# A change to a kernel

A Trainium2 kernel in raw Bass. Each change is traced through the code before it is run; then its result is given, and at the end why.

## The inputs

From the reference program:

~~~python
kernel_name = 'mk_xattn_ffn_d2_seqx_r4_3a98b7'
~~~

The reference program's inputs, by name, type and shape:

~~~text
x: float32 [4, 512, 512]
ctx_2048: float32 [4, 512, 512]
mask_BxS2_bk0: bool [4, 512]
L0_ffn_gate_w: float32 [1408, 512]
L0_ffn_up_w: float32 [1408, 512]
L0_ffn_down_w: float32 [512, 1408]
L0_ffn_gate_s: float32 [1408]
L0_ffn_up_s: float32 [1408]
L0_ffn_down_s: float32 [512]
L1_ffn_w_gate: float32 [2048, 512]
L1_ffn_w_up: float32 [2048, 512]
L1_ffn_w_down: float32 [512, 2048]
~~~

## The kernel

This version passes the check below. Parts that the changes do not touch are left out, as marked.

~~~python
import concourse.bass as bass
from concourse import mybir
from contextlib import ExitStack
T, D, B, S2 = 2048, 512, 4, 512
I0, I1 = 1408, 2048
P = 128
NT = T // P
TPB = NT // B
KD = D // P
C0, C1 = I0 // P, I1 // P
PAIRS = NT // 2
FP8_MAX, ACT_FLOOR, W_FLOOR = 448.0, 1e-4, 1e-6
# ... lines 13 to 21 left out
def fused_blocks(nc, x, ctx_t, ctx_n, mask, gate_t, up_t, down_t, gate_s, up_s, down_s,
                 wg_t, wu_t, wd_t, had512, had128, eye, half, out):
    fp32, bf16, fp16 = mybir.dt.float32, mybir.dt.bfloat16, mybir.dt.float16
# ... lines 25 to 27 left out
    AX = mybir.AxisListType
    RMAX, RADD = bass.bass_isa.ReduceOp.max, bass.bass_isa.ReduceOp.add
    with ExitStack() as ctx:
        def sb(name, shape, dt=fp32):
            return ctx.enter_context(nc.sbuf_tensor(name, shape, dt))
        def sem(name):
            return ctx.enter_context(nc.semaphore(name))
        X = sb("X", [P, NT, D])
        H512 = sb("H512", [P, KD, D], fp16)
        H128 = sb("H128", [P, P])
        I32 = sb("I32", [P, P])
        I16 = sb("I16", [P, P], fp16)
        mhalf = sb("mhalf", [P, 1])
        bn, mv, carrier, ve, rstd = {}, {}, {}, {}, {}
        for r in ("a", "b"):
            bn[r], mv[r], carrier[r] = sb("bn_" + r, [P, 2, 6]), sb("mv_" + r, [P, 2, 2]), sb("carrier_" + r, [P, 2])
            ve[r], rstd[r] = sb("ve_" + r, [P, 2, 1]), sb("rstd_" + r, [P, 2, 1])
        room = {"a": "a", "b": "b", "c": "a", "d": "b"}
        gs = sb("gs", [P, C0])
        us = sb("us", [P, C0])
        ds_bc = sb("ds_bc", [P, D])
        one_bf = sb("one_bf", [1, P], bf16)
        ones = sb("ones", [16, P])
        one_f = ones[0:1, :]
# ... lines 52 to 58 stand in the diff
        thr = sb("thr", [P, 3])
        nthr = sb("nthr", [P, 3])
        cmx = sb("cmx", [P, B, 16])
        cmx_top = sb("cmx_top", [16, B])
        cmx_diag = sb("cmx_diag", [16, B, 16])
        cinv = sb("cinv", [P, B, 16])
        csd = sb("csd", [P, B, 16])
        KB = 256
        arena = sb("arena", [P, 161 * KB])
        def cut(kb, words, dt=fp32):
            a = arena[:, int(kb * KB):int(kb * KB) + words]
            return a if dt == fp32 else a.bitcast(dt)
        gW = cut(0, 2816, fp16).rearrange("p (k i) -> p k i", k=KD)
        uW = cut(11, 2816, fp16).rearrange("p (k i) -> p k i", k=KD)
        dW = cut(22, 2816, fp16).rearrange("p (c n) -> p c n", c=C0)
# ... lines 74 to 89 stand in the diff
        xlT = cut(60, 1024, fp16).rearrange("p (k m) -> p k m", k=KD)
        b_xn = [cut(64 + 2 * t, 512) for t in range(4)]
        b_sil = [cut(72 + 2 * u, 256) for u in range(2)]
# ... lines 93 to 100 left out
        ctxs = cut(96, 16384).rearrange("p (e t k m) -> p e t k m", e=B, t=2, k=KD)
# ... lines 102 to 111 left out
        yrh = yr.bitcast(fp16).rearrange("p (c m t) -> p c m t", m=P, t=2)
# ... lines 113 to 116 left out
        d_xh = cut(20, 256, fp16).rearrange("p (k m) -> p k m", k=KD)
        d_xl = cut(21, 256, fp16).rearrange("p (k m) -> p k m", k=KD)
        d_r = cut(22, 512)
        drh = d_r.bitcast(fp16).rearrange("p (k m t) -> p k m t", m=P, t=2)
# ... lines 121 to 126 stand in the diff
        ps = ctx.enter_context(nc.psum_tensor("ps", [P, 8, 512], fp32))
        def bank(i):
            return ps[:, i, :]
        def bank4(i):
            return ps[:, i, :].rearrange("p (k m) -> p k m", k=4)
        x_in = [sem(f"x_in{e}") for e in range(B)]
        x0_in = [sem("x_in_tile0"), sem("x_in_tile1")]
        cT0_in = [sem(f"cT_in0_{b}") for b in range(KD)]
        cT_in, const_in, row_in, had_in = [sem(f"cT_in{e}") for e in range(B)], sem("const_in"), sem("row_in"), sem("had_in")
        c_round, c_pround = sem("c_round"), sem("c_pool_round")
        gu_in, dn_in = sem("gate_up_in"), sem("down_in")
        w1a_in = [sem("w1a_in0"), sem("w1a_in1")]
# ... lines 139 to 154 stand in the diff
        c_xn_r, c_tp, c_xT_r, c_sc, c_neg, c_p_r, c_ptp, c_pT_r, c_ro, c_norm, c_add = (
            sem("c_" + n) for n in ("xn_ready", "transposed", "xT_ready", "scores", "neg_max", "probs", "probs_transposed", "pT_ready", "readout", "norm", "added"))
        d_xn_r, d_tp, d_xh_r, d_xl_r, d_f, d_fsm, d_fr, d_qtp, d_qT_r, d_gu, d_sil_r, d_h_r = (
            sem("d_" + n) for n in ("xn_ready", "transposed", "xh_ready", "xl_ready", "fwht", "front_smalls", "front_rounded", "q_transposed", "qT_ready", "gate_up", "silu", "hidden"))
        d_bf0, d_bfp, d_bfl = sem("d_butterfly_first"), sem("d_butterfly_pool"), sem("d_butterfly_last_tile")
        d_htp, d_hT_r, d_y, d_Y_r, d_ysm, d_yr, d_yqtp, d_yqT_r, d_dn, d_add = (
            sem("d_" + n) for n in ("h_transposed", "hT_ready", "y_product", "Y_ready", "y_smalls", "y_rounded", "yq_transposed", "yqT_ready", "down", "added"))
        out_done = sem("out_done")
        x_v = x.rearrange("(t p) d -> p t d", p=P)
        out_v = out.rearrange("(t p) d -> p t d", p=P)
        def tile_of(t, j):
            return t[:, bass.ds(j, 1), :].rearrange("p a d -> p (a d)")
        def wait(eng, s, v):
            if not isinstance(v, int) or v > 0:
                eng.wait_ge(s, v)
        def tiles(eng, body, lead, lag, start=None, stop=None):
            first = lag + 2 + lag % 2
            end = NT - lead - (NT - lead) % 2
            for k in range(-lead if start is None else start, first):
                body(k, k % 2)
            with eng.Fori(first // 2, end // 2) as pair:
                for u in range(2):
                    body(2 * pair + u, u)
            for k in range(end, NT + lag if stop is None else stop):
                body(k, k % 2)
        def blocks(t, e):
# ... lines 181 to 186 stand in the diff
            return n % 2 + (0 if at(j, NT - 2) or at(j, NT - 1) else 6)
        def yq_bank(j, n):
            return n + (2 if at(j, NT - 3) or at(j, NT - 2) or at(j, NT - 1) else 6)
# ... lines 190 to 198 left out
        w1_src = [w.rearrange("(k p) i -> p k i", p=P) for w in (wg_t, wu_t)] + [wd_t.rearrange("(c p) n -> p c n", p=P)]
        def w1_chunk(n):
            if n < 8:
                return w1_src[n // 4][:, n % 4, :]
            return w1_src[2][:, 4 * (n - 8):4 * (n - 8) + 4, :]
        @block.sync
# ... lines 205 to 211 stand in the diff
            sp.dma_start(X[:, 0, :], x_v[:, 0, :]).then_inc(x0_in[0], 16)
            for dst, src in ((mhalf[:, :], half), (I32[:, :], eye)):
                sp.dma_start(dst, src).then_inc(const_in, 16)
            sp.dma_start(X[:, 1, :], x_v[:, 1, :]).then_inc(x0_in[1], 16)
            sp.dma_start(ctxT[:, 0, 3, :], ctx_t[0][3 * P:4 * P, :]).then_inc(cT0_in[3], 16)
            sp.dma_start(X[:, 2:4, :], x_v[:, 2:4, :]).then_inc(x_in[0], 16)
            for dst, src in ((gs[:, :], gate_s), (us[:, :], up_s), (ds_row[:, :], down_s), (cut(156, 512).bitcast(i32)[0:1, :], mask)):
                sp.dma_start(dst, src).then_inc(row_in, 16)
            sp.wait_ge(gu_in, 32)
            ctx_load(1)
            x_load(1)
            for dst, src in ((H128[:, :], had128), (H512[:, :, :], had512.rearrange("(k p) m -> p k m", p=P))):
                sp.dma_start(dst, src).then_inc(had_in, 16)
# ... lines 225 to 250 stand in the diff
                    sp.wait_ge(w1_done, n - 1)
                sp.dma_start(w1raw[n % 2], w1_chunk(n)).then_inc(w1_in[n % 2], 16)
            for j in range(NT):
                sp.wait_ge(d_add, j + 1)
                sp.dma_start(out_v[:, j, :], X[:, j, :]).then_inc(out_done, 16)
            sp.wait_ge(out_done, 16 * NT)
        @block.gpsimd
        def _(pool):
            def root(g, j, u):
                r = room[g]
                pool.wait_ge(st_step[g], 4 * j + 4)
# ... lines 262 to 278 stand in the diff
            for dst, src, done in ((gW, gate_t.rearrange("(k p) i -> p k i", p=P), gu_in),
                                   (uW, up_t.rearrange("(k p) i -> p k i", p=P), gu_in),
                                   (dW, down_t.rearrange("(c p) n -> p c n", p=P), dn_in)):
# ... lines 282 to 284 left out
            root("a", 2, 0)
            root("b", 0, 0)
            root("b", 1, 1)
# ... lines 288 to 296 stand in the diff
                    root("a", n0 + 2, 0)
                if g % 2 == 0 and e < B:
# ... lines 299 to 306 stand in the diff
            def first_tile_subtract(s):
                if s == 0:
                    pool.wait_ge(d_bf0, 2)
# ... lines 310 to 313 left out
                nc.gpsimd.tensor_tensor(b[:, :, 1, :], a[:, :, 0, :], a[:, :, 1, :], ALU.subtract).then_inc(d_bfp, 1)
            def pool_stages(j, u):
                pool.wait_ge(d_bf0, 2 * j + 2)
                for s, (src, dst) in enumerate(((HB, HA[u]), (HA[u], HD), (HD, HC[u]))):
# ... lines 318 to 324 left out
                    nc.gpsimd.tensor_tensor(b[:, :, 0, :], a[:, :, 0, :], a[:, :, 1, :], ALU.add).then_inc(d_bfp, 1)
                    nc.gpsimd.tensor_tensor(b[:, :, 1, :], a[:, :, 0, :], a[:, :, 1, :], ALU.subtract).then_inc(d_bfp, 1)
            def d_body(k, u):
# ... lines 328 to 334 left out
                elif on(k - 1):
                    pool_stages(k - 1, 1 - u)
            tiles(pool, d_body, 2, 1, stop=NT)
        def half_bank(i):
            return ps[:, i, :].bitcast(fp16).rearrange("p (c m) -> p c m", c=8)
        qT_bank = ps[:, 4, 0:256].bitcast(fp16).rearrange("p (k m) -> p k m", k=KD)
        @block.scalar
        def _(act):
# ... lines 343 to 362 stand in the diff
                wait(act, a_round, 4 * j - 4)
# ... lines 364 to 387 stand in the diff
                wait(act, b_gu, C0 * (j // 2 - 1))
                nc.scalar.activation(xhT[:, :, at:at + P], bank4(2 + j % 2), ACT.Copy).then_inc(b_xh_r, 1)
            def b_silu(g, c):
# ... lines 391 to 393 left out
                nc.scalar.activation(b_sil[n % 2], bank(n % 2)[:, 0:2 * P], ACT.Silu, scale=gs[:, c:c + 1]).then_inc(b_sil_r, 1)
            def b_high(g, c):
# ... lines 396 to 398 left out
                    wait(act, b_dn, 2 * g - 2)
                nc.scalar.activation(hh[:, c, at:at + 2 * P], b_h[n % 2], ACT.Copy).then_inc(b_hh_r, 1)
            def b_group(g):
# ... lines 402 to 438 stand in the diff
            context_scaled(0, 1)
            a_scale(0)
# ... lines 441 to 456 stand in the diff
            act.wait_ge(row_in, 64)
            for g in range(PAIRS):
                b_group(g)
            def c_body(k, u):
                w = 1 - u
                if on(k + 1):
                    act.wait_ge(c_tp, k + 2)
                    wait(act, c_sc, k)
                    nc.scalar.activation(c_xT[w], bank4(w), ACT.Copy).then_inc(c_xT_r, 1)
                if on(k - 1):
                    act.wait_ge(c_ptp, k)
                    wait(act, c_ro, k - 2)
                    nc.scalar.activation(c_pT[w], bank4(4 + w), ACT.Copy).then_inc(c_pT_r, 1)
                if at(k, NT - 2):
                    d_high(0)
                if on(k):
# ... lines 473 to 475 left out
                    nc.scalar.activation(c_p[u], bank(2 + u), ACT.Exp, bias=c_sm[:, u, 1:2], scale=SM_SCALE,
                                         accum_out=c_sm[:, u, 2:3]).then_inc(c_p_r, 1)
# ... lines 478 to 481 left out
            def d_high(j):
                act.wait_ge(d_tp, j + 1)
                wait(act, d_f, j)
                nc.scalar.activation(d_xh, bank4(front_bank(j, 0)), ACT.Copy).then_inc(d_xh_r, 1)
            def d_round(j, w):
                act.wait_ge(d_fsm, 6 * j + 6)
                wait(act, d_qtp, j)
                nc.scalar.activation(d_r, bank(front_bank(j, 1)), ACT.Copy, bias=ROUND_HALF,
                                     scale=f_sm[:, w, 3:4]).then_inc(d_fr, 1)
            def d_turned(j, w):
                act.wait_ge(d_qtp, j + 1)
                wait(act, d_gu, 4 * j - 4)
                nc.scalar.activation(d_qT[w], qT_bank, ACT.Copy, bias=-HALF_OFFSET).then_inc(d_qT_r, 1)
            tiles(act, c_body, 1, 1)
            def d_silu(k, u, n):
# ... lines 497 to 499 left out
                nc.scalar.activation(d_sil[n % 2], bank(2 * (n % 2)), ACT.Silu, scale=f_sm[:, u, 4:5]).then_inc(d_sil_r, 1)
            def y_round(j, u, i):
# ... lines 502 to 504 left out
                nc.scalar.activation(yr[:, 1024 * i:1024 * i + 1024], Y[:, 1024 * i:1024 * i + 1024], ACT.Copy,
                                     bias=ROUND_HALF, scale=y_sm[:, u, 7:8]).then_inc(d_yr, 1)
# ... lines 507 to 601 left out
        def _(dve):
            V = nc.vector
            def stats(g, j, u):
# ... lines 605 to 607 left out
                V.bn_stats(bn[r][:, u, :], tile_of(X, j)).then_inc(s, 1)
# ... lines 609 to 612 left out
                V.tensor_scalar(ve[r][:, u, :], mv[r][:, u, 1:2], LN_EPS, None, ALU.add).then_inc(s, 1)
            def norm(g, j, u, dst, ready):
                r = room[g]
                dve.wait_ge(st_rstd[g], j + 1)
                V.tensor_scalar(dst, tile_of(X, j), mv[r][:, u, 0:1], rstd[r][:, u, :], ALU.subtract, ALU.mult).then_inc(ready, 1)
            def first_context_max(b):
                dve.wait_ge(cT0_in[b], 16)
                V.tensor_reduce(cmx[:, 0, 4 * b:4 * b + 4], ctxT[:, 0, b, :].rearrange("p (n m) -> p n m", m=P), AX.X, ALU.max,
                                apply_absolute_value=True).then_inc(c_amax0, 1)
            def context_max(e):
                dve.wait_ge(cT_in[e], 16)
# ... lines 624 to 649 stand in the diff
                else:
                    dve.wait_ge(x_in[j // 4], 16)
                stats("a", j, j % 2)
# ... lines 653 to 659 stand in the diff
                dve.wait_ge(a_xn_r, j + 1)
                V.tensor_reduce(a, a_xn[u].rearrange("p (b m) -> p b m", m=P), AX.X, ALU.max,
                                apply_absolute_value=True).then_inc(a_smalls, 1)
                dve.wait_ge(a_smalls, n + 1)
                V.tensor_scalar(back, a, ACT_FLOOR, 1.0 / FP8_MAX, ALU.max, ALU.mult).then_inc(a_smalls, 1)
                dve.wait_ge(a_smalls, n + 2)
                V.reciprocal(to8, back).then_inc(a_smalls, 1)
            def a_rounding(j):
                u, n = j % 2, 4 * j
                dve.wait_ge(a_v_r, 4 * j + 4)
                wait(dve, a_round, n)
                V.tensor_scalar(a_pow.bitcast(i32), a_v[u].bitcast(i32), EXPONENT, None, ALU.bitwise_and).then_inc(a_round, 1)
                dve.wait_ge(a_round, n + 1)
                V.tensor_scalar(a_grid, a_pow, E4M3_LEAST, ROUND_E4M3, ALU.max, ALU.mult).then_inc(a_round, 1)
# ... lines 674 to 684 stand in the diff
            def b_norm(j):
                wait(dve, b_tp, j - 3)
                norm("b", j, j % 2, b_xn[j % 4], b_xn_r)
            def b_low(j):
                at = j % 4 * P
                dve.wait_ge(b_xh_r, j + 1)
                V.tensor_tensor(xlT[:, :, at:at + P], bank4(2 + j % 2), xhT[:, :, at:at + P], ALU.subtract).then_inc(b_xl_r, 1)
            V.memset(ones[:, :], 1.0).then_inc(ones_r, 1)
            V.memset(one_bf[:, :], 1.0).then_inc(ones_r, 1)
            a_stats(0)
            a_stats(1)
# ... lines 696 to 698 left out
            V.tensor_copy(I16[:, :], I32[:, :]).then_inc(eye16, 1)
            context_top(0)
# ... lines 701 to 705 left out
            context_rounding(0, 0, 0)
            a_rounding(0)
            context_grid(0, 2)
            context_rounding(0, 2, 2)
# ... lines 710 to 719 stand in the diff
            b_low(0)
            b_norm(1)
            b_low(1)
            def mask_rows():
                dve.wait_ge(row_in, 64)
# ... lines 725 to 731 stand in the diff
                dve.wait_ge(prep, 3)
                V.tensor_scalar(thr[:, :], wscale[:, :], 0.5, None, ALU.mult).then_inc(prep, 1)
                V.tensor_scalar(nthr[:, :], wscale[:, :], -0.5, None, ALU.mult).then_inc(prep, 1)
            def b_hidden(g, c):
# ... lines 736 to 738 left out
                V.scalar_tensor_tensor(b_h[n % 2], bank(n % 2)[:, 2 * P:4 * P], us[:, c:c + 1], b_sil[n % 2],
                                       ALU.mult, ALU.mult).then_inc(b_h_r, 1)
            def h_low(g, c):
# ... lines 742 to 745 left out
                V.tensor_tensor(hl[:, c, at:at + 2 * P], b_h[n % 2], hh[:, c, at:at + 2 * P], ALU.subtract).then_inc(b_hl_r, 1)
            def round_weights(n, u, i):
# ... lines 748 to 751 left out
                V.scalar_tensor_tensor(W1[:, bass.ds(n, 1), :].rearrange("p a w -> p (a w)"), w1raw[u], thr[:, bass.ds(i, 1)],
                                       b_mark[u], ALU.is_gt, ALU.subtract).then_inc(w1_done, 1)
            def b_down(j):
# ... lines 755 to 757 left out
                V.tensor_tensor(b_tmp[t % 2], bank(6 + t % 2), ds_bc[:, :], ALU.mult).then_inc(b_scaled, 1)
                dve.wait_ge(b_scaled, j + 1)
                V.tensor_tensor(tile_of(X, j), tile_of(X, j), b_tmp[t % 2], ALU.add).then_inc(b_add, 1)
            def b_group(g):
                n0, n1, more = 2 * g + 2, 2 * g + 3, g + 1 < PAIRS
                e = g // 2 + 1
                ahead = g % 2 == 0 and e < B
                for c in range(C0):
                    if c == 0 and g:
                        b_down(2 * g - 1)
                    b_hidden(g, c)
                    if c >= 1:
                        h_low(g, c - 1)
# ... lines 771 to 799 stand in the diff
                    a_residual(n1)
                    b_stats(n1)
                    if n0 + 2 < NT:
                        a_stats(n0 + 2)
                    b_norm(n1)
                    if n0 + 2 < NT:
                        a_norm(n0 + 2)
                    if g == 0:
                        dve.wait_ge(ds_r, 1)
                    b_low(n0)
                    b_down(2 * g)
                    b_low(n1)
                    if ahead:
# ... lines 813 to 816 left out
            def c_body(k, u):
# ... lines 818 to 822 left out
                if on(k - 1):
# ... lines 824 to 828 left out
                    V.tensor_tensor(c_sm[:, w, 4:5], c_sm[:, w, 3:4], valid[:, bass.ds(e, 1)], ALU.mult).then_inc(c_norm, 1)
# ... lines 830 to 838 left out
                if on(k):
                    dve.wait_ge(c_sc, k + 1)
                    wait(dve, c_p_r, k - 1)
                    V.tensor_reduce(c_sm[:, u, 0:1], bank(2 + u), AX.X, ALU.max, negate=True).then_inc(c_neg, 1)
                    dve.wait_ge(c_neg, 2 * k + 1)
                    V.tensor_scalar(c_sm[:, u, 1:2], c_sm[:, u, 0:1], SM_SCALE, None, ALU.mult).then_inc(c_neg, 1)
# ... lines 845 to 1005 left out
        def _(pe):
            M = nc.tensor.matmul
            def transposes(dst, src, eye_sb, done):
                for b in range(KD):
# ... lines 1010 to 1041 stand in the diff
                wait(pe, b_h_r, n - 1)
                for i, W in enumerate((gW, uW)):
                    for b in range(KD):
                        for part in (xhT, xlT):
                            last = M(bank(n % 2)[:, 2 * P * i:2 * P * i + 2 * P], W[:, b, c * P:c * P + P], part[:, b, at:at + 2 * P],
                                     start=(b == 0 and part is xhT), stop=(b == KD - 1 and part is xlT))
                last.then_inc(b_gu, 1)
# ... lines 1049 to 1054 stand in the diff
                    for part in (hh, hl):
                        last = M(bank(6 + j % 2), part[:, c, at:at + P], dW[:, c, :],
                                 start=(c == 0 and part is hh), stop=(c == C0 - 1 and part is hl))
                last.then_inc(b_dn, 1)
            def b_group(g):
                n0, n1, more = 2 * g + 2, 2 * g + 3, g + 1 < PAIRS
                e = g // 2 + 1
                ahead = g % 2 == 0 and e < B
                pe.wait_ge(b_xl_r, 2 * g + 2)
# ... lines 1064 to 1080 stand in the diff
                        M(bank(2)[:, 0:B], one_f, vrow[:, :], start=True, stop=True).then_inc(valid_ps, 1)
                if g == 0:
                    pe.wait_ge(dn_in, 16)
                    pe.wait_ge(ds_r, 1)
                b_down(2 * g)
                if more:
                    b_turn(n0)
                    b_turn(n1)
# ... lines 1089 to 1091 left out
            def c_body(k, u):
# ... lines 1093 to 1101 left out
                if on(k):
# ... lines 1103 to 1107 left out
                    for b in range(KD):
                        last = M(bank(2 + u), c_xT[u][:, b, :],
                                 ctxs[:, bass.ds(B - 1 - e, 1), 0, b, :].rearrange("p a m -> p (a m)"), start=False, stop=(b == KD - 1))
                    last.then_inc(c_sc, 1)
# ... lines 1112 to 1119 left out
                if on(k - 1):
# ... lines 1121 to 1123 left out
                    for b in range(KD):
                        last = M(bank(6 + w), c_pT[w][:, b, :],
                                 ctxs[:, bass.ds(B - 1 - e, 1), 1, b, :].rearrange("p a m -> p (a m)"), start=(b == 0), stop=(b == KD - 1))
                    last.then_inc(c_ro, 1)
# ... lines 1128 to 1131 left out
            def d_front(j):
# ... lines 1133 to 1136 left out
                for b in range(KD):
                    for part in (d_xh, d_xl):
                        last = M(bank(front_bank(j, 1)), part[:, b, :], H512[:, b, :],
                                 start=(b == 0 and part is d_xh), stop=(b == KD - 1 and part is d_xl))
                last.then_inc(d_f, 1)
            def q_turn(j):
                pe.wait_ge(d_fr, j + 1)
                for b in range(KD):
                    last = nc.tensor.transpose(qT_bank[:, b, :], drh[:, b, :, 0], I16[:, :])
                last.then_inc(d_qtp, 1)
            def gate_up(k, u, n):
# ... lines 1148 to 1150 left out
                for i, W in enumerate((Wg, Wu)):
                    for b in range(KD):
                        last = M(bank(2 * (n % 2) + i), d_qT[u][:, b, :], W[:, b, D * n:D * n + D],
# ... lines 1154 to 1192 left out
            def h_last_bits(j, n):
# ... lines 1194 to 1201 left out
                for b in range(4):
                    last = M(bank(y_bank(j, n))[:, b * P:b * P + P], hT[:, 4 * n + b, :], H128[:, :], start=True, stop=True)
                last.then_inc(d_y, 1)
            def yq_turn(j):
# ... lines 1206 to 1209 left out
                for n in range(2):
                    pe.wait_ge(d_yr, 2 * j + n + 1 if not at(j, NT - 1) else 2 * j + 2 * n + 2)
                    for b in range(8):
                        last = nc.tensor.transpose(half_bank(yq_bank(j, n))[:, b, :], yrh[:, 8 * n + b, :, 0], I16[:, :])
                    last.then_inc(d_yqtp, 1)
            def down(j):
                if at(j, NT - 2) or at(j, NT - 1):
                    pe.wait_ge(d_add, j - 1)
                for c in range(C1):
                    if c % 8 == 0:
                        pe.wait_ge(d_yqT_r, 2 * j + c // 8 + 1)
                    last = M(bank(down_bank(j)), yqT[:, c, :], Wd[:, c, :], start=(c == 0), stop=(c == C1 - 1))
# ... lines 1222 to 1327 left out
~~~

## The check

Each version is built for the chip and then run in the instruction-level simulator with its race detector on. The run must end, and the outputs must be finite and agree with the reference within bounds. A version can fail by a data race, a semaphore race, a deadlock, NaN or inf, wrong values, a read of memory that it has not written, or a refusal by the build. The simulator fills memory that was never written with NaN and refuses most reads of bytes that still belong to an earlier tile.

## Change 1, to the kernel above

~~~diff
--- before.py
+++ after.py
@@ -52,7 +52,7 @@
         mbias = sb("mbias", [1, B * S2], bf16)
         vrow = sb("vrow", [1, B])
         valid = sb("valid", [P, B])
-        wabs = sb("wabs", [P, 3, NT])
+        wabs = sb("wabs", [P, 3, 8])
         wsum = sb("wsum", [P, 3])
         wtot = sb("wtot", [P, 3])
         wscale = sb("wscale", [P, 3])
@@ -74,16 +74,17 @@
         mrow = cut(156, 512).bitcast(u8)[0:1, :]
         ds_row = cut(158, 512)[0:1, :]
         ctxT = cut(96, 4096).rearrange("p (e k m) -> p e k m", e=2, k=KD)
-        wdq = cut(112, 4096).rearrange("p (e k m) -> p e k m", e=2, k=KD)
+        wq = cut(112, 2048, fp16).rearrange("p (e k m) -> p e k m", e=2, k=KD)
+        ctxv = cut(120, 2048).rearrange("p (k m) -> p k m", k=KD)
         a_xn = [cut(128 + 2 * u, 512) for u in range(2)]
         a_v = [cut(132 + 2 * u, 512) for u in range(2)]
         a_pow = cut(136, 512)
         a_grid = cut(138, 512)
         a_t = cut(140, 512)
-        a_q = [cut(142 + 2 * u, 512) for u in range(2)]
-        a_xdq = [cut(146 + 2 * u, 512) for u in range(2)]
-        a_xT = [cut(150 + 2 * u, 512).rearrange("p (k m) -> p k m", k=KD) for u in range(2)]
-        w1a = [cut(84 + 6 * u, 1536).rearrange("p (w m) -> p w m", w=3) for u in range(2)]
+        a_q = [cut(142 + u, 256, fp16) for u in range(2)]
+        a_r = cut(144, 2048).rearrange("p (k m) -> p k m", k=KD)
+        a_xT = [cut(152 + u, 256, fp16).rearrange("p (k m) -> p k m", k=KD) for u in range(2)]
+        w1a = [cut(84 + 4 * u, 1024).rearrange("p (a m) -> p a m", a=2) for u in range(2)]
         hh = cut(34, 2816, fp16).rearrange("p (c m) -> p c m", c=C0)
         hl = cut(45, 2816, fp16).rearrange("p (c m) -> p c m", c=C0)
         xhT = cut(56, 1024, fp16).rearrange("p (k m) -> p k m", k=KD)
@@ -121,6 +122,7 @@
         d_qT = [cut(24 + u, 256, bf16).rearrange("p (k m) -> p k m", k=KD) for u in range(2)]
         d_sil = [cut(26 + 2 * u, 512) for u in range(2)]
         a_sm = sb("a_sm", [P, 2, 3, KD])
+        a_coef = sb("a_coef", [P, 2, 16])
         c_sm = sb("c_sm", [P, 2, 6])
         f_sm = sb("f_sm", [P, 2, 8])
         y_sm = sb("y_sm", [P, 2, 12])
@@ -139,16 +141,16 @@
         w1a_done = sem("w1a_done")
         w1_in = [sem("w1_in0"), sem("w1_in1")]
         w1_mark, w1_done = sem("w1_mark"), sem("w1_done")
-        prep, ones_r, mask_r, wdq_r, eye16 = (
-            sem(n) for n in ("prep", "ones_ready", "mask_ready", "wdq_ready", "eye16"))
+        prep, ones_r, mask_r, eye16 = (
+            sem(n) for n in ("prep", "ones_ready", "mask_ready", "eye16"))
         ds_ps, ds_r, valid_ps, valid_r = sem("ds_ps"), sem("ds_ready"), sem("valid_ps"), sem("valid_ready")
         c_amax0, c_amax, c_turned, c_top, c_all, c_small, c_scaled, c_grid = (
             sem("c_" + n) for n in ("amax0", "amax", "max_turned", "max_top", "all", "small", "scaled", "grid"))
         st_step, st_rstd = {}, {}
         for g in "abcd":
             st_step[g], st_rstd[g] = sem(g + "_stat"), sem(g + "_rstd")
-        a_xn_r, a_smalls, a_v_r, a_round, a_xdq_r, a_tp, a_xT_r, a_mm, a_add = (
-            sem("a_" + n) for n in ("xn_ready", "smalls", "v_ready", "rounding", "xdq_ready", "transposed", "xT_ready", "product", "added"))
+        a_xn_r, a_smalls, a_v_r, a_round, a_coef_r, a_tp, a_xT_r, a_mm, a_sc, a_two, a_sum, a_add = (
+            sem("a_" + n) for n in ("xn_ready", "smalls", "v_ready", "rounding", "coef_ready", "transposed", "xT_ready", "product", "scaled", "two_scaled", "summed", "added"))
         b_xn_r, b_tp, b_xh_r, b_xl_r, b_gu, b_sil_r, b_h_r, b_hh_r, b_hl_r, b_dn, b_scaled, b_add = (
             sem("b_" + n) for n in ("xn_ready", "transposed", "xh_ready", "xl_ready", "gate_up", "silu", "hidden", "hid_hi", "hid_lo", "down", "scaled", "added"))
         ctx2_in = sem("ctx2_in")
@@ -181,6 +183,22 @@
             return t[:, e, :, :].rearrange("p k (n m) -> p (k n) m", m=P)
         def spread(t, e):
             return t[:, e, :].unsqueeze(2).to_broadcast([P, 16, P])
+        def on_act(j):
+            return 2 if j < 2 else 4
+        def scaled(j):
+            return 4 * max(j - 2, 0) + 2 * min(j, 2)
+        def a_bank(j, b):
+            return (((2, 3, 5, 6), (0, 1, 7, 5))[j] if j < 2 else ((2, 3, 5, 7), (6, 2, 3, 5))[j % 2])[b]
+        def context_ready(eng, e, b):
+            if e == 0:
+                s, v = (c_pround, 2) if b == 1 else (c_round, 2 * b + 2 if b == 0 else 2 * b)
+            else:
+                s, v = (c_pround, 4 * e + 2 * b) if b < 2 else (c_round, 4 * e + 2 * b)
+            eng.wait_ge(s, v)
+        def context_used(eng, e):
+            eng.wait_ge(c_pround, 4 * e + 2)
+            eng.wait_ge(c_round, 4 * e + 6)
+        turn_half = ps[:, 4, 0:256].bitcast(fp16).rearrange("p (k m) -> p k m", k=KD)
         def at(k, n):
             return isinstance(k, int) and k == n
         def turn_bank(j, n):
@@ -205,7 +223,7 @@
         def _(sp):
             def ctx_load(e):
                 if e >= 2:
-                    sp.wait_ge(wdq_r, KD * (e - 1))
+                    context_used(sp, e - 2)
                 sp.dma_start(ctxT[:, e % 2, :, :], ctx_t[e].rearrange("(k p) m -> p k m", p=P)).then_inc(cT_in[e], 16)
             def x_load(e):
                 sp.dma_start(X[:, TPB * e:TPB * e + TPB, :], x_v[:, TPB * e:TPB * e + TPB, :]).then_inc(x_in[e], 16)
@@ -225,26 +243,29 @@
             x_load(2)
             x_load(3)
             def w1a_load(k):
+                i, m = k // 8, k % 8
                 if k >= 2:
-                    sp.wait_ge(w1a_done, 3 * (k - 1))
-                for i in range(2):
-                    sp.dma_start(w1a[k % 2][:, i, :], w1_src[i][:, k // 4, D * (k % 4):D * (k % 4) + D]).then_inc(w1a_in[k % 2], 16)
-                sp.dma_start(w1a[k % 2][:, 2, :], w1_src[2][:, k, :]).then_inc(w1a_in[k % 2], 16)
-            for k in range(NT):
+                    sp.wait_ge(w1a_done, k - 1)
+                part = w1_src[2][:, 2 * m:2 * m + 2, :] if i == 2 else (
+                    w1_src[i][:, m // 2, 1024 * (m % 2):1024 * (m % 2) + 1024].rearrange("p (a n) -> p a n", a=2))
+                sp.dma_start(w1a[k % 2], part).then_inc(w1a_in[k % 2], 16)
+            for k in range(18):
                 if k == 2:
                     ctx_load(2)
-                elif k == 8:
+                elif k == 9:
                     ctx_load(3)
                 w1a_load(k)
             sp.wait_ge(mask_r, 2)
             sp.wait_ge(ds_ps, 1)
             sp.wait_ge(a_add, NT)
             for e in range(B):
+                for k in range(18 + 2 * e, min(20 + 2 * e, 24)):
+                    w1a_load(k)
                 if e:
                     sp.wait_ge(ctx2_in, 32 * e)
                 for t, src in enumerate((ctx_t, ctx_n)):
                     sp.dma_start(ctxs[:, B - 1 - e, t, :, :], src[e].rearrange("(k p) m -> p k m", p=P)).then_inc(ctx2_in, 16)
-            sp.wait_ge(w1a_done, 3 * NT)
+            sp.wait_ge(w1a_done, 24)
             sp.wait_ge(b_add, NT)
             for n in range(12):
                 if n >= 2:
@@ -262,17 +283,10 @@
                 nc.gpsimd.tensor_tensor(rstd[r][:, u, :], ve[r][:, u, :], mhalf[:, :], ALU.pow).then_inc(st_rstd[g], 1)
             def context_add(e, b):
                 pool.wait_ge(c_grid, 8 * e + (8 if e else 2 * b + 2))
-                nc.gpsimd.tensor_tensor(wdq[:, e % 2, b, :], wdq[:, e % 2, b, :], ctxT[:, e % 2, b, :], ALU.add).then_inc(c_pround, 1)
+                nc.gpsimd.tensor_tensor(ctxv[:, b, :], ctxv[:, b, :], ctxT[:, e % 2, b, :], ALU.add).then_inc(c_pround, 1)
             def context_subtract(e, b, n):
                 pool.wait_ge(c_pround, n)
-                nc.gpsimd.tensor_tensor(wdq[:, e % 2, b, :], wdq[:, e % 2, b, :], ctxT[:, e % 2, b, :], ALU.subtract).then_inc(c_pround, 1)
-            def context_back(e, b):
-                if b < 2:
-                    pool.wait_ge(c_pround, 4 * e + 2 * b)
-                else:
-                    pool.wait_ge(c_round, 4 * e + 2 * b)
-                part = wdq[:, e % 2, b, :].rearrange("p (n m) -> p n m", m=P)
-                nc.gpsimd.tensor_tensor(part, part, spread(csd, e)[:, 4 * b:4 * b + 4, :], ALU.mult).then_inc(wdq_r, 1)
+                nc.gpsimd.tensor_tensor(wq[:, e % 2, b, :], ctxv[:, b, :], ctxT[:, e % 2, b, :], ALU.subtract).then_inc(c_pround, 1)
             pool.wait_ge(const_in, 32)
             root("a", 0, 0)
             root("a", 1, 1)
@@ -288,9 +302,6 @@
             for g in range(PAIRS - 1):
                 n0, n1, e = 2 * g + 2, 2 * g + 3, g // 2 + 1
                 root("a", n1, 1)
-                if g % 2 == 1 and e < B:
-                    context_back(e, 2)
-                    context_back(e, 3)
                 root("b", n0, 0)
                 root("b", n1, 1)
                 if n0 + 2 < NT:
@@ -299,8 +310,6 @@
                     for b in range(2):
                         context_add(e, b)
                         context_subtract(e, b, 4 * e - 1 + 2 * b)
-                    context_back(e, 0)
-                    context_back(e, 1)
             pool.wait_ge(prep, 1)
             nc.gpsimd.partition_all_reduce(wtot[:, :], wsum[:, :], P, RADD).then_inc(prep, 1)
             tiles(pool, lambda k, u: on(k) and root("c", k, u), 0, 0)
@@ -343,20 +352,12 @@
             def context_scaled(e, b):
                 act.wait_ge(c_small, 2 * e + 2)
                 if b == 0:
-                    wait(act, a_mm, 4 * e - 4)
+                    if e:
+                        context_used(act, e - 1)
                 for n in range(4):
-                    last = nc.scalar.activation(wdq[:, e % 2, b, n * P:n * P + P], ctxT[:, e % 2, b, n * P:n * P + P], ACT.Copy,
+                    last = nc.scalar.activation(ctxv[:, b, n * P:n * P + P], ctxT[:, e % 2, b, n * P:n * P + P], ACT.Copy,
                                                 scale=cinv[:, e, 4 * b + n:4 * b + n + 1])
                 last.then_inc(c_scaled, 1)
-            def first_context_back(b):
-                if b == 1:
-                    act.wait_ge(c_pround, 2)
-                else:
-                    act.wait_ge(c_round, 2 * b + 2 if b == 0 else 2 * b)
-                for n in range(4):
-                    last = nc.scalar.activation(wdq[:, 0, b, n * P:n * P + P], wdq[:, 0, b, n * P:n * P + P], ACT.Copy,
-                                                scale=csd[:, 0, 4 * b + n:4 * b + n + 1])
-                last.then_inc(wdq_r, 1)
             def a_scale(j):
                 u = j % 2
                 act.wait_ge(a_smalls, 3 * j + 3)
@@ -364,24 +365,21 @@
                 for b in range(KD):
                     nc.scalar.activation(a_v[u][:, b * P:b * P + P], a_xn[u][:, b * P:b * P + P], ACT.Copy,
                                          scale=a_sm[:, u, 2, b:b + 1]).then_inc(a_v_r, 1)
-            def a_back(j):
-                u = j % 2
-                act.wait_ge(a_round, 4 * j + 4)
-                wait(act, a_tp, j - 1)
-                for b in range(KD):
-                    nc.scalar.activation(a_xdq[u][:, b * P:b * P + P], a_q[u][:, b * P:b * P + P], ACT.Copy,
-                                         scale=a_sm[:, u, 1, b:b + 1]).then_inc(a_xdq_r, 1)
             def a_evac(j):
                 act.wait_ge(a_tp, j + 1)
-                wait(act, a_mm, j - 1)
-                nc.scalar.activation(a_xT[j % 2], bank4(4), ACT.Copy).then_inc(a_xT_r, 1)
+                wait(act, a_mm, 4 * j - 4)
+                nc.scalar.activation(a_xT[j % 2], turn_half, ACT.Copy).then_inc(a_xT_r, 1)
+            def a_scaled_back(j, b):
+                act.wait_ge(a_mm, 4 * j + b + 1)
+                act.wait_ge(a_coef_r, j + 1)
+                wait(act, a_add, j)
+                for n in range(4):
+                    last = nc.scalar.activation(a_r[:, b, n * P:n * P + P], bank(a_bank(j, b))[:, n * P:n * P + P], ACT.Copy,
+                                                scale=a_coef[:, j % 2, 4 * b + n:4 * b + n + 1])
+                last.then_inc(a_sc, 1)
             def weight_sums(k):
-                if k >= NT:
-                    return
-                act.wait_ge(w1a_in[k % 2], 48 * (k // 2) + 48)
-                for i in range(3):
-                    nc.scalar.activation(w1a[k % 2][:, i, :], w1a[k % 2][:, i, :], ACT.Abs,
-                                         accum_out=wabs[:, i, k:k + 1]).then_inc(w1a_done, 1)
+                act.wait_ge(w1a_in[k % 2], 16 * (k // 2) + 16)
+                nc.scalar.activation(w1a[k % 2], w1a[k % 2], ACT.Abs, accum_out=wabs[:, k // 8, k % 8:k % 8 + 1]).then_inc(w1a_done, 1)
             def b_evac(j):
                 at = j % 4 * P
                 act.wait_ge(b_tp, j + 1)
@@ -402,37 +400,44 @@
                 n0, n1, more = 2 * g + 2, 2 * g + 3, g + 1 < PAIRS
                 e = g // 2 + 1
                 ahead = g % 2 == 0 and e < B
-                sums = (0, 0, 3, 5, 8, 10, 13, 16)
                 for c in range(C0):
                     b_silu(g, c)
                     if c >= 1:
                         b_high(g, c - 1)
                     if more:
-                        if c == 2:
-                            a_back(n0)
-                        if c == 4:
+                        if c == 3:
                             a_evac(n0)
                             a_scale(n1)
                         if c == 7:
-                            a_back(n1)
-                        if c == 8:
                             a_evac(n1)
-                        if c in (0, 6, 9):
-                            k = sums[g] + (0, 6, 9).index(c)
-                            if k < sums[g + 1]:
-                                weight_sums(k)
-                    elif c == 6:
-                        act.wait_ge(valid_ps, 1)
-                        nc.scalar.activation(valid[:, :], bank(2)[:, 0:B], ACT.Copy).then_inc(valid_r, 1)
+                        if 4 <= c <= 6:
+                            a_scaled_back(n0, c - 4)
+                        if c == 7:
+                            a_scaled_back(n0, 3)
+                        if c >= 8:
+                            a_scaled_back(n1, c - 8)
+                    else:
+                        if c == 6:
+                            act.wait_ge(valid_ps, 1)
+                            nc.scalar.activation(valid[:, :], bank(2)[:, 0:B], ACT.Copy).then_inc(valid_r, 1)
+                        if 1 <= c <= 6:
+                            weight_sums(17 + c)
                 b_high(g, C0 - 1)
                 if more:
+                    a_scaled_back(n1, 3)
                     if ahead:
                         for b in range(KD):
                             context_scaled(e, b)
                     if n0 + 2 < NT:
                         a_scale(n0 + 2)
+                    if not ahead:
+                        for k in range(3 * g - 3, 3 * g):
+                            weight_sums(k)
                     b_evac(n0)
                     b_evac(n1)
+                    if ahead and g:
+                        for k in range(3 * g - 3, 3 * g):
+                            weight_sums(k)
             for b in range(KD - 1):
                 act.dma_start(ctxT[:, 0, b, :], ctx_t[0][b * P:b * P + P, :]).then_inc(cT0_in[b], 16)
             context_scaled(0, 0)
@@ -441,16 +446,14 @@
             context_scaled(0, 2)
             context_scaled(0, 3)
             a_scale(1)
-            first_context_back(0)
-            a_back(0)
-            first_context_back(1)
             a_evac(0)
-            first_context_back(2)
-            a_back(1)
-            first_context_back(3)
             act.wait_ge(ds_ps, 1)
             nc.scalar.activation(ds_bc[:, :], bank(7), ACT.Copy).then_inc(ds_r, 1)
             a_evac(1)
+            a_scaled_back(0, 2)
+            a_scaled_back(0, 3)
+            a_scaled_back(1, 2)
+            a_scaled_back(1, 3)
             a_scale(2)
             b_evac(0)
             b_evac(1)
@@ -624,26 +627,26 @@
                 V.tensor_reduce(cmx[:, e, :], blocks(ctxT, e % 2), AX.X, ALU.max, apply_absolute_value=True).then_inc(c_amax, 1)
             def context_top(e):
                 dve.wait_ge(c_turned, e + 1)
-                V.tensor_reduce(cmx_top[:, e:e + 1], ps[0:16, 2, 0:P], AX.X, ALU.max).then_inc(c_top, 1)
+                V.tensor_reduce(cmx_top[:, e:e + 1], ps[0:16, 6, 0:P], AX.X, ALU.max).then_inc(c_top, 1)
                 dve.wait_ge(c_top, 2 * e + 1)
                 V.tensor_scalar(cmx_diag[:, e, :], I32[0:16, 0:16], cmx_top[:, e:e + 1], None, ALU.mult).then_inc(c_top, 1)
             def context_scales(e):
                 dve.wait_ge(c_all, e + 1)
-                V.tensor_scalar(csd[:, e, :], ps[:, 2, 256:272], W_FLOOR, 1.0 / FP8_MAX, ALU.max, ALU.mult).then_inc(c_small, 1)
+                V.tensor_scalar(csd[:, e, :], ps[:, 6, 256:272], W_FLOOR, 1.0 / FP8_MAX, ALU.max, ALU.mult).then_inc(c_small, 1)
                 dve.wait_ge(c_small, 2 * e + 1)
                 V.reciprocal(cinv[:, e, :], csd[:, e, :]).then_inc(c_small, 1)
             def context_grid(e, b):
-                w, grid = wdq[:, e % 2, b, :], ctxT[:, e % 2, b, :]
+                w, grid = ctxv[:, b, :], ctxT[:, e % 2, b, :]
                 dve.wait_ge(c_scaled, 4 * e + b + 1)
                 V.tensor_scalar(grid.bitcast(i32), w.bitcast(i32), EXPONENT, None, ALU.bitwise_and).then_inc(c_grid, 1)
                 dve.wait_ge(c_grid, 8 * e + 2 * b + 1)
                 V.tensor_scalar(grid, grid, E4M3_LEAST, ROUND_E4M3, ALU.max, ALU.mult).then_inc(c_grid, 1)
             def context_rounding(e, b, n):
-                w, grid = wdq[:, e % 2, b, :], ctxT[:, e % 2, b, :]
+                w, grid = ctxv[:, b, :], ctxT[:, e % 2, b, :]
                 dve.wait_ge(c_grid, 8 * e + 2 * b + 2)
                 V.tensor_tensor(w, w, grid, ALU.add).then_inc(c_round, 1)
                 dve.wait_ge(c_round, n + 1)
-                V.tensor_tensor(w, w, grid, ALU.subtract).then_inc(c_round, 1)
+                V.tensor_tensor(wq[:, e % 2, b, :], w, grid, ALU.subtract).then_inc(c_round, 1)
             def a_stats(j):
                 if j < 2:
                     dve.wait_ge(x0_in[j], 16)
@@ -653,7 +656,6 @@
             def a_norm(j):
                 u = j % 2
                 wait(dve, a_v_r, 4 * j - 4)
-                wait(dve, a_xdq_r, 4 * j - 4)
                 norm("a", j, u, a_xn[u], a_xn_r)
                 n = 3 * j
                 a, back, to8 = (a_sm[:, u, i, :] for i in range(3))
@@ -674,11 +676,30 @@
                 dve.wait_ge(a_round, n + 2)
                 V.tensor_tensor(a_t, a_v[u], a_grid, ALU.add).then_inc(a_round, 1)
                 dve.wait_ge(a_round, n + 3)
-                wait(dve, a_xdq_r, 4 * j - 4)
+                wait(dve, a_tp, j - 1)
                 V.tensor_tensor(a_q[u], a_t, a_grid, ALU.subtract).then_inc(a_round, 1)
+            def a_scales(j):
+                u, e = j % 2, j // 4
+                dve.wait_ge(a_smalls, 3 * j + 2)
+                dve.wait_ge(c_small, 2 * e + 1)
+                wait(dve, a_sc, scaled(j - 1))
+                V.tensor_tensor(a_coef[:, u, :].rearrange("p (b n) -> p b n", b=KD), csd[:, e, :].rearrange("p (b n) -> p b n", b=KD),
+                                a_sm[:, u, 1, :].unsqueeze(2).to_broadcast([P, KD, 4]), ALU.mult).then_inc(a_coef_r, 1)
+            def a_two_scaled(j):
+                dve.wait_ge(a_mm, 4 * j + 2)
+                dve.wait_ge(a_coef_r, j + 1)
+                first = a_bank(j, 0)
+                for_two = a_coef[:, j % 2, 0:8].unsqueeze(2).to_broadcast([P, 8, P])
+                V.tensor_tensor(a_r[:, 0:2, :].rearrange("p b (n m) -> p (b n) m", m=P),
+                                ps[:, first:first + 2, :].rearrange("p b (n m) -> p (b n) m", m=P), for_two, ALU.mult).then_inc(a_two, 1)
             def a_residual(j):
-                dve.wait_ge(a_mm, j + 1)
-                V.tensor_tensor(tile_of(X, j), tile_of(X, j), bank(5), ALU.add).then_inc(a_add, 1)
+                dve.wait_ge(a_sc, scaled(j + 1))
+                if j < 2:
+                    dve.wait_ge(a_two, j + 1)
+                V.tensor_tensor(a_r[:, 0:2, :], a_r[:, 0:2, :], a_r[:, 2:4, :], ALU.add).then_inc(a_sum, 1)
+                for i in range(2):
+                    dve.wait_ge(a_sum, 2 * j + i + 1)
+                    V.tensor_tensor(tile_of(X, j), tile_of(X, j), a_r[:, i, :], ALU.add).then_inc(a_add if i else a_sum, 1)
             def b_stats(j):
                 dve.wait_ge(a_add, j + 1)
                 stats("b", j, j % 2)
@@ -710,10 +731,14 @@
             a_rounding(1)
             context_grid(0, 3)
             context_rounding(0, 3, 4)
+            a_scales(0)
+            a_scales(1)
             a_stats(2)
+            a_two_scaled(0)
             a_norm(2)
             a_residual(0)
             b_stats(0)
+            a_two_scaled(1)
             a_residual(1)
             b_norm(0)
             b_stats(1)
@@ -725,7 +750,7 @@
                 V.tensor_reduce(vrow[:, :], mrow[:, :].rearrange("p (e m) -> p e m", e=B), AX.X, ALU.max).then_inc(mask_r, 1)
                 V.tensor_scalar(mbias[:, :], mrow[:, :], 1.0, -MASKED, ALU.subtract, ALU.mult).then_inc(mask_r, 1)
             def weight_scales():
-                dve.wait_ge(w1a_done, 3 * NT)
+                dve.wait_ge(w1a_done, 24)
                 V.tensor_reduce(wsum[:, :], wabs[:, :, :], AX.X, ALU.add).then_inc(prep, 1)
                 dve.wait_ge(prep, 2)
                 V.tensor_scalar(wscale[:, :], wtot[:, :], 1.0 / (D * I1), Q_EPS, ALU.mult, ALU.max).then_inc(prep, 1)
@@ -771,29 +796,32 @@
                     if more:
                         if c == 0:
                             a_rounding(n0)
+                            a_scales(n0)
+                        if c == 1:
+                            a_stats(n1)
                         if c == 2:
-                            a_stats(n1)
-                        if c == 3:
                             a_norm(n1)
                         if c == 5:
                             a_rounding(n1)
+                            a_scales(n1)
                         if c == 7:
                             a_residual(n0)
+                        if c == 8:
                             b_stats(n0)
                         if c == 9:
                             b_norm(n0)
                         if ahead:
+                            if c == 3:
+                                context_max(e)
                             if c == 4:
-                                context_max(e)
-                            if c == 8:
                                 context_top(e)
-                            if c == 10:
+                            if c == 6:
                                 context_scales(e)
-                        elif e < B and c in (1, 4):
-                            context_rounding(e, 2 + c // 4, 4 * e + 2 + 2 * (c // 4))
+                        elif e < B and c in (1, 3):
+                            context_rounding(e, 2 + c // 2, 4 * e + 2 + 2 * (c // 2))
                         elif g == 6 and c == 6:
                             mask_rows()
-                    elif c == 2:
+                    elif c == 9:
                         weight_scales()
                 h_low(g, C0 - 1)
                 if more:
@@ -1010,32 +1038,42 @@
                     last = nc.tensor.transpose(dst[:, b, :], src[:, b * P:b * P + P], eye_sb)
                 last.then_inc(done, 1)
             def a_turn(j):
-                pe.wait_ge(a_xdq_r, 4 * j + 4)
+                pe.wait_ge(a_round, 4 * j + 4)
                 wait(pe, a_xT_r, j)
-                transposes(bank4(4), a_xdq[j % 2], I32[:, :], a_tp)
+                transposes(turn_half, a_q[j % 2], I16[:, :], a_tp)
             def a_product(j):
                 e, u = j // 4, j % 2
                 pe.wait_ge(a_xT_r, j + 1)
-                wait(pe, a_add, j)
+                if j >= 2 and u == 0:
+                    pe.wait_ge(b_scaled, j - 2)
+                if j == 0:
+                    pe.wait_ge(c_small, 2)
+                if j % 4 == 3 and e + 1 < B:
+                    pe.wait_ge(c_small, 2 * e + 4)
                 for b in range(KD):
                     if e == 0 or j % 4 == 0:
-                        pe.wait_ge(wdq_r, KD * e + b + 1)
-                    last = M(bank(5), a_xT[u][:, b, :], wdq[:, e % 2, b, :], start=(b == 0), stop=(b == KD - 1))
-                last.then_inc(a_mm, 1)
+                        context_ready(pe, e, b)
+                    if j == 1 and b == 2:
+                        pe.wait_ge(ds_r, 1)
+                    if j == 1 and b == 3:
+                        pe.wait_ge(a_sc, 1)
+                    if j >= 2 and u == 1 and b:
+                        pe.wait_ge(a_sc, scaled(j - 1) + b)
+                    M(bank(a_bank(j, b)), a_xT[u][:, b, :], wq[:, e % 2, b, :], start=True, stop=True).then_inc(a_mm, 1)
             def max_turn(e):
                 if e == 0:
                     pe.wait_ge(c_amax0, KD)
                 else:
                     pe.wait_ge(c_amax, e)
-                nc.tensor.transpose(ps[0:16, 2, 0:P], cmx[:, e, :], I32[:, :]).then_inc(c_turned, 1)
+                nc.tensor.transpose(ps[0:16, 6, 0:P], cmx[:, e, :], I32[:, :]).then_inc(c_turned, 1)
             def max_spread(e):
                 pe.wait_ge(c_top, 2 * e + 2)
-                M(ps[:, 2, 256:272], ones[:, :], cmx_diag[:, e, :], start=True, stop=True).then_inc(c_all, 1)
+                M(ps[:, 6, 256:272], ones[:, :], cmx_diag[:, e, :], start=True, stop=True).then_inc(c_all, 1)
             def b_turn(j):
                 pe.wait_ge(b_xn_r, j + 1)
                 wait(pe, b_xl_r, j - 1)
-                if j % 2 == 0:
-                    pe.wait_ge(c_small, 2 * min((j + 2) // 4, B - 1) + 2)
+                if j >= 2:
+                    pe.wait_ge(a_sc, scaled(j // 2 * 2 + 1) + 2 + j % 2)
                 transposes(bank4(2 + j % 2), b_xn[j % 4], I32[:, :], b_tp)
             def gate_up_b(g, c):
                 n, at = C0 * g + c, g % 2 * 2 * P
@@ -1049,6 +1087,8 @@
             def b_down(j):
                 g, at = j // 2, j % 4 * P
                 wait(pe, b_scaled, j - 1)
+                if j + 2 < NT:
+                    pe.wait_ge(a_sc, scaled(j // 2 * 2 + 3) + (1 if j % 2 == 0 else 0))
                 for c in range(C0):
                     if j % 2 == 0:
                         pe.wait_ge(b_hl_r, C0 * g + c + 1)
@@ -1064,17 +1104,17 @@
                 for c in range(C0):
                     gate_up_b(g, c)
                     if more:
-                        if c == 4:
+                        if c == 2:
                             a_turn(n0)
+                        if c == 3:
+                            a_product(n0)
                         if c == 6:
-                            a_product(n0)
-                        if c == 8:
                             a_turn(n1)
-                        if c == 10:
+                        if c == 7:
                             a_product(n1)
-                        if ahead and c == 6:
+                        if ahead and c == 4:
                             max_turn(e)
-                        if ahead and c == 9:
+                        if ahead and c == 5:
                             max_spread(e)
                     elif c == 4:
                         pe.wait_ge(mask_r, 2)
~~~

### Trace

1. Hunks in order.
 - `wabs` becomes [P,3,8].
 - Arena: `wdq` becomes `wq` (fp16, 112-120 KB) plus `ctxv` (120-128). `a_q` is fp16 at 142 and 143, `a_r` 144-152, `a_xT` fp16 at 152 and 153, `w1a` 84-92.
 - New `a_coef` tile. `wdq_r` and `a_xdq_r` go; `a_coef_r`, `a_sc`, `a_two`, `a_sum` come.
 - Helpers `scaled`, `a_bank`, `context_ready`, `context_used`, `turn_half` (bank 4).
 - SP: 24 single `w1a` loads, 18 early and 6 in the ctxs loop.
 - Pool: `context_back` gone, the subtract writes `wq`.
 - ACT: `a_scaled_back`, new `weight_sums` schedule.
 - DVE: max scratch moves from bank 2 to bank 6; `a_scales`, `a_two_scaled`, a new `a_residual`.
 - PE: four single-bank matmuls per tile, moved waits and moved trips.

2. Arena. `a_r` is 2048 words, 8 KB, 144 to 152; `a_xT` ends at 154, below `mrow` at 156. `wq` holds 2048 words as fp16 for 2·4·512 elements, which fits. Nothing overlaps.

3. Legality. `a_q` and `I16` are fp16 and `turn_half` is fp16 PSUM, so the transpose keeps its dtype. The Trainium skill's PSUM page says 2-byte transposes write words in pairs; each run of 128 is even and aligned. Pool's `context_subtract` touches SBUF only. `a_two_scaled` has one PSUM input. `I16` is written by DVE before `a_rounding(0)`, and `a_turn` waits `a_round` ≥ 4 from that FIFO engine.

4. Arithmetic. PSUM block b is q_x[b]·wq[b]; `a_coef[4b+n]` is `csd[4b+n]` times `a_sm[...,1,b]`. The residual adds rows 0+2 and 1+3, then both into X. E4M3 grid values to 448 are exact in fp16.

5. Semaphore counts for `scaled`. scaled(1)=2, scaled(2)=4, scaled(3)=8. ACT increments `a_sc` twice for tiles 0 and 1 (b=2,3), four times after. `a_sum` rises by 2 per tile and `a_add` by 1, matching waits `2j+1` and `2j+2`.

6. Context counts. e=0: rounding of b=0,2,3 gives c_round 2,4,6; Pool's b=1 gives c_pround 2; `context_ready` asks exactly these. e=1: Pool gives 4 and 6, DVE 8 and 10; asked `4e+2b` gives 4, 6, 8, 10. `context_used(0)` asks 2 and 6. Consistent.

7. Does single `ctxv`, or `wq[e%2]`, get overwritten early? `context_scaled(e,0)` waits `context_used(act, e-1)`. The removed `a_mm` wait protected the old `wdq[e%2]`. For e=2, ACT reaches it after `a_scaled_back(7,3)`, hence after a_mm ≥ 32, and DVE and Pool follow through c_scaled and c_grid. All readers of tiles 0-3 are done.

8. Banks at startup. Tile 0 uses 2,3,5,6; tile 1 uses 0,1,7,5. Bank 6 held the max scratch: `if j == 0: pe.wait_ge(c_small, 2)`. Bank 7 held ds: `ds_r`. Bank 5 reuse: `a_sc` ≥ 1, the first being tile 0's b=2. `b_turn(0)` on bank 2 needs b_xn_r ≥ 1, after `a_two_scaled(0)` on DVE. `gate_up_b(0,0)` on bank 0 needs b_xl_r ≥ 2, after `a_two_scaled(1)`.

9. Banks in a middle trip, g=2, n0=6, n1=7. Product 6 writes 2,3,5,7 after b_scaled ≥ 4, so `b_down(3)` has left bank 7 and `b_down(2)` bank 6; b_xl_r ≥ 6 covers 2,3 and, through `a_residual(5)`, bank 5. `max_turn(3-1)` at c=4 uses bank 6, free by the same wait. Product 7 on bank 6 waits c_small ≥ 2·1+4=6, which is context 2's scales. Its b=1,2,3 on banks 2,3,5 wait scaled(6)+1,2,3, reads of exactly those banks.

10. Later users of those banks. `b_turn(6)` waits scaled(7)+2, so tile 7's bank 2 is read; `b_turn(7)` waits +3, bank 3. `b_down(4)` waits scaled(7)+1, bank 6; odd j waits scaled(7), all of tile 6 including bank 7. No collision is left.

11. Reuse of small buffers on one engine. `a_r`: ACT waits `a_add` ≥ j; DVE's `a_two_scaled(1)` follows `b_stats(0)`, which waits a_add ≥ 1. `a_coef[u]`: `wait(dve, a_sc, scaled(j - 1))` covers tile j-2, and `a_two` is awaited in the residual. `a_sm` row 1 overwritten by `a_norm(2)`: `a_two_scaled(0)` has already waited `a_coef_r`. `a_q[u]`: a_tp ≥ j-1. `a_xT[u]`: a_mm ≥ 4j-4.

12. Can g=1 deadlock? n0=4, e=1. PE at c=3 needs c_round 10 from DVE c=3, which needs only gate_up 3, already issued, and ACT's `b_high` before `a_evac`. ACT c=3 needs `a_turn(4)` (PE c=2) and `a_norm(5)` (DVE c=2). PE c=6 needs `a_rounding(5)` at DVE c=5, fed by `a_scale(5)` at ACT c=3. PE c=7 needs `a_evac(5)`, first at ACT c=7, and `scaled_back(4,2)` from c=6. ACT c=8 needs `a_residual(4)` at DVE c=7, which needs ACT c=7. For ahead groups, `context_max` 3, `max_turn` 4, `context_top` 4, `max_spread` 5, `context_scales` 6 run forward. The loop unwinds.

13. Is startup stuck on ds? ACT waits ds_ps ahead of `a_evac(1)` both before and after the change, so the ds matmul cannot depend on product 1. PE's top-level order stands in lines left out; the printed waits agree with it.

14. Weights. g=1..6 sum k=0..17, g=7 sums 18..23 at c=1..6. Load k waits `w1a_done` ≥ k-1. Loads 18+ wait a_add=16, met in g=6; `w1a_load(18)` needs 17, also g=6. One DMA per count: 16·(k//2)+16. Load 8 needs 7 sums, met in g=3, then `ctx_load(3)` is ready for g=4. `weight_scales` at c=9 waits 24 from ACT c=6.

15. ctxs writes 144-160 after a_add ≥ 16, `mask_r` and `ds_ps`; `a_r`, `a_xT`, `mrow` and `ds_row` are finished. The other slots hold retired context buffers.

16. Weighing. No fault was found. The riskiest new access is the product of an odd tile reusing banks 2,3,5 while ACT drains the even tile; `pe.wait_ge(a_sc, scaled(j - 1) + b)` closes it. The remaining doubt lies in the unprinted preamble. The forecast is a pass.

Verdict before the run: it passes the check (chance of passing: 83 in 100).

### Result

The version passed the check. It also gave the right result on a Trainium2 chip.

## Why change 1 passed

A near version failed with a data race:

~~~text
PsumBankConflict: PSUM bank conflict (core 0): PE WRITE(ps) and the earlier DVE READ(ps) both use PSUM bank 4, partitions 0-31, and nothing orders them: the earlier instruction is DVE instruction #112 and engine PE is only synchronized with DVE instructions through #108.
Prior Instruction I-2557 : DVE TensorReduce wait:S[c_max_turned]>=2 out=[dt.float32@cmx_top_set+1:[[4, 16], [1, 1]]] in=[dt.float32@ps_set+2304:[[4096, 16], [1, 128]]] op=AluOpType.max axis=AxisListType.X  update:S[c_max_top]++1
[cut]
~~~

From that version to this one:

~~~diff
--- before.py
+++ after.py
@@ -628,10 +628,10 @@
             def context_top(e):
                 dve.wait_ge(c_turned, e + 1)
-                V.tensor_reduce(cmx_top[:, e:e + 1], ps[0:16, 4, 2 * P:3 * P], AX.X, ALU.max).then_inc(c_top, 1)
+                V.tensor_reduce(cmx_top[:, e:e + 1], ps[0:16, 6, 0:P], AX.X, ALU.max).then_inc(c_top, 1)
                 dve.wait_ge(c_top, 2 * e + 1)
                 V.tensor_scalar(cmx_diag[:, e, :], I32[0:16, 0:16], cmx_top[:, e:e + 1], None, ALU.mult).then_inc(c_top, 1)
             def context_scales(e):
                 dve.wait_ge(c_all, e + 1)
-                V.tensor_scalar(csd[:, e, :], ps[:, 4, 384:400], W_FLOOR, 1.0 / FP8_MAX, ALU.max, ALU.mult).then_inc(c_small, 1)
+                V.tensor_scalar(csd[:, e, :], ps[:, 6, 256:272], W_FLOOR, 1.0 / FP8_MAX, ALU.max, ALU.mult).then_inc(c_small, 1)
                 dve.wait_ge(c_small, 2 * e + 1)
                 V.reciprocal(cinv[:, e, :], csd[:, e, :]).then_inc(c_small, 1)
@@ -814,7 +814,7 @@
                             if c == 3:
                                 context_max(e)
+                            if c == 4:
+                                context_top(e)
                             if c == 6:
-                                context_top(e)
-                            if c == 8:
                                 context_scales(e)
                         elif e < B and c in (1, 3):
@@ -1047,4 +1047,8 @@
                 if j >= 2 and u == 0:
                     pe.wait_ge(b_scaled, j - 2)
+                if j == 0:
+                    pe.wait_ge(c_small, 2)
+                if j % 4 == 3 and e + 1 < B:
+                    pe.wait_ge(c_small, 2 * e + 4)
                 for b in range(KD):
                     if e == 0 or j % 4 == 0:
@@ -1062,8 +1066,8 @@
                 else:
                     pe.wait_ge(c_amax, e)
-                nc.tensor.transpose(ps[0:16, 4, 2 * P:3 * P], cmx[:, e, :], I32[:, :]).then_inc(c_turned, 1)
+                nc.tensor.transpose(ps[0:16, 6, 0:P], cmx[:, e, :], I32[:, :]).then_inc(c_turned, 1)
             def max_spread(e):
                 pe.wait_ge(c_top, 2 * e + 2)
-                M(ps[:, 4, 384:400], ones[:, :], cmx_diag[:, e, :], start=True, stop=True).then_inc(c_all, 1)
+                M(ps[:, 6, 256:272], ones[:, :], cmx_diag[:, e, :], start=True, stop=True).then_inc(c_all, 1)
             def b_turn(j):
                 pe.wait_ge(b_xn_r, j + 1)
@@ -1109,7 +1113,7 @@
                         if c == 7:
                             a_product(n1)
+                        if ahead and c == 4:
+                            max_turn(e)
                         if ahead and c == 5:
-                            max_turn(e)
-                        if ahead and c == 7:
                             max_spread(e)
                     elif c == 4:
~~~

The change makes `a_bank` give bank 6 to tile 0's last product and, from tile 3 on, to odd tiles' first product, and bank 6 also holds the context-maximum scratch that DVE reads. In group 0, PE writes it in `max_turn(1)` and `max_spread(1)`, DVE reads it in `context_top(1)` and `context_scales(1)`, and `a_product(3)` overwrites it. `pe.wait_ge(c_small, 2 * e + 4)` asks for 4. Only context 1's `reciprocal` brings that, after the last bank 6 read. Tile 0 has `c_small` ≥ 2; tiles 7 and 11 ask for 6 and 8.

The near version kept the scratch in bank 4, which `turn_half` also uses. Its message names `context_top(1)`: the reduce waits `c_max_turned` ≥ 2 and reads offset 2304 = 4·512 + 256. The PE write is not named; likely it is `a_turn(3)` at `c == 6`. That turn waits `a_round` ≥ 16 from `a_rounding(3)` at DVE `c == 5`. After its last operation come `a_scales`, `b_hidden`, `h_low` and then `context_top`: four instructions, #109 to #112 if that last operation is #108. In the passing version only PE and ACT touch bank 4 in these loops, and `a_turn` waits `a_xT_r`.

The rule comes from the message and the PSUM page of the Trainium skill: two engines' accesses to one bank and quadrant must be ordered, disjoint columns included.

The trace in hindsight. The forecast was right. Step 9 decided it, with step 8 for tile 0: "Product 7 on bank 6 waits c_small ≥ 2·1+4=6" recounts correctly. Step 16 instead ranked the `a_sc` waits on banks 2, 3 and 5 as riskiest; the near run failed over the scratch bank.

Step 15 is false in "The other slots hold retired context buffers": 96 to 128 KB does, but 128 to 144 KB held `a_xn`, `a_v`, `a_pow`, `a_grid`, `a_t` and `a_q`. They too are finished once `a_add` reaches 16.

Step 13 rested on left-out PE lines. The simulator run settles that the startup order does not deadlock there; the separate chip run gave the right result.

To carry over. When scratch in a PSUM bank moves to another bank, find that bank's next PE writer and check that its wait covers the last DVE read of the scratch, disjoint columns included, rather than an earlier DVE instruction.
